# A change to a kernel

A Trainium2 kernel in raw Bass. Each change is traced through the code before it is run; then its result is given, and at the end why.

## The inputs

From the reference program:

~~~python
kernel_name = 'mk_lm_tower_d1_tok_ids512_r4_755688'
~~~

The reference program's inputs, by name, type and shape:

~~~text
x: int32 [32, 512]
L0_tok_pos_table: float32 [512, 128]
L0_tok_nest_table: float32 [16, 128]
L0_tok_seg_table: float32 [8, 128]
L0_tok_W: float32 [384, 128]
L0_attn_qkv_w: float32 [384, 128]
L0_attn_qkv_b: float32 [384]
L0_attn_out_w: float32 [128, 128]
L0_attn_out_b: float32 [128]
L0_ffn_gate_w: float32 [4, 128]
L0_ffn_thr_w: float32 [1, 128]
L0_ffn_fc1_w: float32 [4, 128, 128]
L0_ffn_lora_A: float32 [4, 128, 16]
L0_ffn_lora_B: float32 [4, 16, 128]
L0_ffn_fc2_w: float32 [4, 128, 128]
~~~

## The kernel

This version passes the check below. Parts that the changes do not touch are left out, as marked.

~~~python
from contextlib import ExitStack
import concourse.bass as bass
from concourse import mybir
ALU = mybir.AluOpType
ACT = mybir.ActivationFunctionType
AX = mybir.AxisListType
F32 = mybir.dt.float32
BF16 = mybir.dt.bfloat16
I32 = mybir.dt.int32
P = 128
NSEQ, S = 32, 512
NT = S // P
NH, HC = 8, 16
NE, NR = 4, 16
Q = 32
NNEST, NSEG = 16, 8
SEGROW = 64
HOT = 96
STK = 6 * HC
KROWS = STK + 3 * NH
SLOTS = 16
WREP = 1
TILES = NH * NT
MSTART = 8
RING, MIX = 3, 4
U = 4
HB, H2 = 5, 2
PE_ORDER = [("max", 0), ("scores", 0), ("product", 0), ("scores", 1), ("max", 1), ("values", 0)]
PRODUCTS = [
    ("project", -2), ("v", 3), ("q", 3), ("low", -3), ("k", 3), ("xn2T", -2), ("out", -3), ("gates", -2),
    ("turn_gates", -2), ("fc1_0", -2), ("fc1_1", -2), ("embed", 4), ("mT", 1), ("fc1_2", -2), ("fc1_3", -2), ("none", None),
]
BESIDE = {3: 3, 7: 7, 11: 12}
ACT_WORK = [
    (2, 1, "v", 3, 0), (4, 0, "ctx", -1, 1), (5, 1, "qk", 3, 0), (5, 2, "xn2T", -2, 0), (6, 2, "qk", 3, 1),
    (8, 0, "gates", -2, 0), (9, 0, "gate_exp", -2, 0), (9, 1, "relu", -2, 0), (10, 1, "relu", -2, 1),
    (12, 0, "mT", 1, 0), (12, 0, "ctx", 0, 0), (12, 1, "wT", -2, 0), (13, 1, "relu", -2, 2), (14, 1, "relu", -2, 3),
]
DVE_WORK = [
    (0, 1, "add_attention", -2, 0), (1, 0, "stats2", -2, 0), (1, 1, "stats2", -2, 1), (2, 0, "moments2", -2, 0),
    (2, 1, "add_qk", 3, 0), (4, 0, "weigh", -3, 0), (5, 0, "add_qk", 3, 1), (6, 1, "finish", -3, 0), (7, 1, "invert_den", -1, 0),
    (8, 1, "gate", -2, 0), (9, 1, "gate", -2, 1), (9, 2, "hot", 4, 0), (10, 0, "gate", -2, 2), (10, 0, "gate", -2, 3),
    (11, 1, "add_pos", 4, 0), (12, 0, "stats1", 4, 0), (12, 1, "stats1", 4, 1), (13, 0, "moments1", 4, 0),
]
POOL_WORK = [
    ("add_bias", 3, 0), ("rstd2", -2, 0), ("norm2", -2, 0), ("scale", 3, 0), ("scale", 3, 1),
    ("second", 3, 0), ("residual", 3, 0), ("third", 3, 0), ("second", 3, 1), ("residual", 3, 1), ("third", 3, 1),
    ("v", 3, 0), ("normalise", -1, 0), ("rstd1", 4, 0),
]
SP_WORK = [
    ("ids", 4, 0), ("den_out", -1, 1), ("den_in", -1, 0), ("piece", 3, (0, 0)), ("piece", 3, (0, 1)),
    ("out", -3, 0), ("rden_out", -1, 0), ("piece", 3, (0, 2)), ("piece", 3, (1, 0)), ("rden_in", -1, 0),
    ("piece", 3, (1, 1)), ("piece", 3, (1, 2)), ("den_out", 0, 0), ("max_in", 1, 0), ("weights_out", -2, 0),
    ("rstd_out", 4, 0), ("weights_in", -2, 0), ("rstd_in", 4, 0), ("stack", 3, 0), ("stack", 3, 1),
]
EPS = 1e-5
QSCALE = HC ** -0.5
STACK = [(0, 0, 3), (3 * HC, 1, 2), (5 * HC, 2, 1)]
def tower(nc, x, posT, catT, consts, ident, tokW, qkvT, qkb, bv, ob, woT, wo_q, gateT, fc1T, loA, loBT, fc2T, out):
    ids_dram = nc.dram_tensor("ids_dram", (NSEQ, 2, S), BF16, kind="Internal").ap()
    stack_dram = nc.dram_tensor("stack_dram", (2, HC, 3, NH, S), BF16, kind="Internal").ap()
    den_dram = nc.dram_tensor("den_dram", (NH, S), F32, kind="Internal").ap()
    rden_dram = nc.dram_tensor("rden_dram", (2, 4, 2, S), F32, kind="Internal").ap()
    rstd_dram = nc.dram_tensor("rstd_dram", (S,), F32, kind="Internal").ap()
    w_dram = nc.dram_tensor("w_dram", (NE, WREP, S), F32, kind="Internal").ap()
    with ExitStack() as ctx:
        def sb(name, shape, dt=F32):
            return ctx.enter_context(nc.sbuf_tensor(name, shape, dt))
        def sem(name):
            return ctx.enter_context(nc.semaphore(name))
        sc = ctx.enter_context(nc.psum_tensor("sc", [P, RING, S], F32))
        pv = ctx.enter_context(nc.psum_tensor("pv", [P, S], F32))
        mix = ctx.enter_context(nc.psum_tensor("mix", [P, MIX, S], F32))
        def aux(name, n=NT):
            bank = mix[:, (3 * [p for p, _ in PRODUCTS].index(name) + 1) % MIX]
            return bank if n == 1 else bank.rearrange("p (j n) -> p j n", j=n)
        def max_bank(m):
            return mix[:, (3 * ((MSTART + m // 2) % SLOTS) + 2 * (m % 2)) % MIX]
# ... lines 79 to 83 left out
        id32 = sb("id32", [P, P])
# ... lines 85 to 103 left out
        minus_half = sb("minus_half", [P, NT])
        eps_sb = sb("eps_sb", [P, NT])
        after = sb("after", [P, 1])
# ... lines 107 to 109 left out
        tab = [probs[0:HOT, 5, 0, :], probs[0:HOT, 5, 1, :], probs[0:HOT, 7, 0, :], probs[0:HOT, 7, 1, :]]
        tab16 = probs[0:HOT, 3, 1, :].bitcast(BF16).rearrange("p (i n) -> p i n", i=2)
        ids_b = sb("ids_b", [HOT, S], BF16)
        onehot = sb("onehot", [HOT, S], BF16)
        h_sb = sb("h_sb", [P, NT, P])
        hb_sb = sb("hb_sb", [P, HB, NT, P])
        bn1 = sb("bn1", [P, NT, 6])
        mv1 = sb("mv1", [P, NT, 2])
        ve1 = sb("ve1", [P, NT])
        rstd1 = sb("rstd1", [P, NT])
        rstdb = sb("rstdb", [P, S])
        v32 = sb("v32", [P, NT, NH, HC])
        qk32 = sb("qk32", [P, 2, S])
        qkr = sb("qkr", [P, 2, S])
        pieces = sb("pieces", [P, 2, 3, S], BF16)
        vals = sb("vals", [P, U, NT, NH, Q])
        qstk = sb("qstk", [P, U, NH, S], BF16)
        kstk = sb("kstk", [P, U, NH, S], BF16)
        negmax = sb("negmax", [P, NH, NT])
        mres = sb("mres", [P, NT, NH])
        mpc = sb("mpc", [P, NT, 3, NH], BF16)
        mT = sb("mT", [3 * NH, S], BF16)
# ... lines 132 to 139 left out
        mv2 = sb("mv2", [P, NT, 2])
        ve2 = sb("ve2", [P, NT])
        rstd2 = sb("rstd2", [P, NT])
        xn2 = sb("xn2", [P, NT, P])
        xn2T = sb("xn2T", [P, S])
# ... lines 145 to 148 left out
        gden = sb("gden", [P, NT, 2])
        grec = sb("grec", [P, NT, 2])
        gsm = sb("gsm", [P, NT, NE])
        gad = sb("gad", [P, NT, NE])
        gsel = sb("gsel", [P, NT, NE])
        wsum = sb("wsum", [P, NT])
        wsafe = sb("wsafe", [P, NT])
        wrec = sb("wrec", [P, NT])
        wts = sb("wts", [P, 2 * NT, NE])
        wT = sb("wT", [NT * NE, P])
        wrow = sb("wrow", [P, S])
        hid = sb("hid", [P, NE, S])
        low = sb("low", [P, S])
        centre = hid[:, 0, 384:512]
        qkvT_sb = hid[:, 0, 0:384].rearrange("p (i n) -> p i n", i=3)
        qkvC = hid[:, 1, 0:384].rearrange("p (i n) -> p i n", i=3)
        posWT = hid[:, 2, :]
        catWT = hid[:, 3, 0:HOT]
        out_sb = sb("out_sb", [P, NT, P])
# ... lines 168 to 176 left out
        s_table = sem("s_table")
        s_idsout = sem("s_idsout")
        s_const = sem("s_const")
        s_pconst = sem("s_pconst")
        s_ids = sem("s_ids")
        s_hot = sem("s_hot")
        s_embmm, s_h, s_hb = sem("s_embmm"), sem("s_h"), sem("s_hb")
        s_bn1, s_mv1, s_ve1, s_rstd1 = (sem(n) for n in ("s_bn1", "s_mv1", "s_ve1", "s_rstd1"))
        s_rstdout, s_rstdin = sem("s_rstdout"), sem("s_rstdin")
        s_centre, s_foldmm, s_fold, s_fold2mm, s_pos = (sem(n) for n in ("s_centre", "s_foldmm", "s_fold", "s_fold2mm", "s_pos"))
        s_raw, s_scaled = sem("s_raw"), sem("s_scaled")
        s_v32, s_vpos = sem("s_v32"), sem("s_vpos")
        s_qmm, s_kmm, s_vmm = sem("s_qmm"), sem("s_kmm"), sem("s_vmm")
        s_qk32 = sem("s_qk32")
        s_v = sem("s_v")
        s_pc0, s_res0, s_pc1, s_pc2 = sem("s_pc0"), sem("s_res0"), sem("s_pc1"), sem("s_pc2")
        s_pcout = [sem(f"s_pcout{a}") for a in "qk"]
        s_stk = [sem(f"s_stk{a}") for a in "qk"]
        s_mxmm, s_max = sem("s_mxmm"), sem("s_max")
# ... lines 196 to 203 left out
        s_bn2, s_mv2, s_ve2, s_rstd2, s_xn2 = sem("s_bn2"), sem("s_mv2"), sem("s_ve2"), sem("s_rstd2"), sem("s_xn2")
# ... lines 205 to 210 left out
        s_wTmm, s_wT, s_wout, s_win = sem("s_wTmm"), sem("s_wT"), sem("s_wout"), sem("s_win")
        s_fc1mm, s_hid = sem("s_fc1mm"), sem("s_hid")
        s_lomm, s_low = sem("s_lomm"), sem("s_low")
        s_outmm, s_out, s_store = sem("s_outmm"), sem("s_out"), sem("s_store")
        def upto(eng, s, b, per=1, k=None):
            k = per if k is None else k
            if isinstance(b, int):
                value = min(per * b + k, per * NSEQ)
                if value > 0:
                    eng.wait_ge(s, value)
            else:
                eng.wait_ge(s, b * per + k)
        def ring_free(eng, s, b, i):
            upto(eng, s, b, TILES, i - RING + 1 if i >= RING else min(i - 1, 0))
        def runs(b):
            return not isinstance(b, int) or 0 <= b < NSEQ
        def steps(eng, step):
            for t in range(-4, NSEQ + 3):
                step(t, t % U)
        block = ctx.enter_context(nc.Block())
        @block.sync
        def _(sp):
            sp.dma_start(xi, x).then_inc(s_x, 16)
            for dst, src in [(posT_sb, posT), (tokW_sb[:], tokW), (catT_sb[:], catT), (const_sb[:], consts), (id32[:], ident)]:
                sp.dma_start(dst, src).then_inc(s_emb_w, 16)
            sp.wait_ge(s_idset, 2)
            sp.dma_start(ids_dram, ids_sb[:]).then_inc(s_idsout, 16)
# ... lines 238 to 241 left out
            def load_ids(b):
                upto(sp, s_hot, b - 1)
                sp.dma_start(ids_b[0:SEGROW, :], ids_dram[b, 0].partition_broadcast(SEGROW)).then_inc(s_ids, 16)
                sp.dma_start(ids_b[SEGROW:HOT, :], ids_dram[b, 1].partition_broadcast(HOT - SEGROW)).then_inc(s_ids, 16)
            def store_piece(b, side, p):
                upto(sp, (s_pc0, s_pc1, s_pc2)[p], b, 2, side + 1)
                if p == 0:
                    upto(sp, s_stk[side], b - 1, 48)
                sp.dma_start(stack_dram[side, :, p].rearrange("c h s -> h c s"),
                             pieces[:, side, p, :]).then_inc(s_pcout[side], 16)
            def load_qstack(b, u):
                upto(sp, s_pcout[0], b, 48)
                upto(sp, s_score, b - U, TILES)
                for row, p, n in STACK:
                    sp.dma_start(qstk[row:row + n * HC, u, :, :],
                                 stack_dram[0, :, p].unsqueeze(1).broadcast_to([HC, n, NH, S])).then_inc(s_stk[0], 16)
            def load_kstack(b, u):
                upto(sp, s_pcout[1], b, 48)
                upto(sp, s_score, b - U, TILES)
                for row, _, n in STACK:
                    sp.dma_start(kstk[row:row + n * HC, u, :, :], stack_dram[1, :, 0:n]).then_inc(s_stk[1], 16)
            def store_den(b, g, u):
                upto(sp, s_ctx, b, 2, g + 1)
                upto(sp, s_denin, b - 1, 16)
                row = (HC, 0)[g]
                sp.dma_start(den_dram[4 * g:4 * g + 4], ctx_sb[row:P:Q, u % 2, g, :]).then_inc(s_denout, 16)
            def store_weights(b):
                upto(sp, s_wT, b)
                upto(sp, s_win, b - 1, 16)
                for r in range(WREP):
                    sp.dma_start(w_dram[:, r].rearrange("e (j n) -> j e n", n=P), wT[:]).then_inc(s_wout, 16)
            def load_max(b, u):
                upto(sp, s_mT, b)
                sp.dma_start(qstk[STK:KROWS, u, :, :],
                             mT[:].unsqueeze(1).broadcast_to([3 * NH, NH, S])).then_inc(s_mrow, 16)
            def load_den(b):
                upto(sp, s_denout, b, 32)
                upto(sp, s_rden, b - 1)
                sp.dma_start(den[:], den_dram.rearrange("h (k s) -> (h k) s", s=Q)).then_inc(s_denin, 16)
            def store_rden(b):
                for g in range(2):
                    upto(sp, s_rdin[g], b - 1, 16)
                upto(sp, s_rden, b)
                for g in range(2):
                    sp.dma_start(rden_dram[g, :, g].rearrange("q (k s) -> q k s", s=Q),
                                 rden[64 * g:64 * g + 64, :]).then_inc(s_rdout, 16)
            def load_rden(b):
                for g in range(2):
                    upto(sp, s_ctxh, b - 1, 2, g + 1)
                    if g == 0:
                        upto(sp, s_rdout, b, 32)
                    sp.dma_start(rdenb[:, g, :],
                                 rden_dram[g].rearrange("q a s -> (q a) s").unsqueeze(1).broadcast_to([8, HC, S])
                                 ).then_inc(s_rdin[g], 16)
            def store_rstd(b):
                upto(sp, s_rstd1, b)
                upto(sp, s_rstdin, b - 1, 16)
                sp.dma_start(rstd_dram.rearrange("(j p) -> p j", p=P), rstd1[:],
                             allow_slow_non_contiguous=True).then_inc(s_rstdout, 16)
            def load_rstd(b):
                upto(sp, s_scaled, b - 1, 2)
                upto(sp, s_rstdout, b, 16)
                sp.dma_start(rstdb[:], rstd_dram.partition_broadcast(P)).then_inc(s_rstdin, 16)
            def load_weights(b):
                upto(sp, s_low, b - 1)
                upto(sp, s_wout, b, 16 * WREP)
                sp.dma_start(wrow[:], w_dram.rearrange("e r s -> (e r) s").unsqueeze(1).broadcast_to([NE * WREP, Q // WREP, S])
                             ).then_inc(s_win, 16)
            def store_out(b):
                upto(sp, s_out, b)
                sp.dma_start(out[b].rearrange("(j p) d -> p j d", p=P), out_sb[:]).then_inc(s_store, 16)
            work = {
# ... lines 314 to 327 left out
            def step(t, u):
                for name, ahead, part in SP_WORK:
                    if runs(t + ahead):
                        work[name](t + ahead, (u + ahead) % U, part)
            nc.disable_value_cache = True
            steps(sp, step)
            nc.disable_value_cache = False
            sp.wait_ge(s_store, 16 * NSEQ)
        @block.gpsimd
        def _(pool):
            for v in range(U):
                pool.memset(vals[:, v, :, 0:4, HC:Q], 1.0).then_inc(s_pconst, 1)
                pool.memset(vals[:, v, :, 4:NH, 0:HC], 1.0).then_inc(s_pconst, 1)
            def rstd(b, mv, ve, rs, s_mv, s_ve, s_rs):
                upto(pool, s_mv, b, NT)
                pool.tensor_tensor(ve[:], mv[:, :, 1], eps_sb[:], ALU.add).then_inc(s_ve, 1)
                upto(pool, s_ve, b)
                pool.tensor_tensor(rs[:], ve[:], minus_half[:], ALU.pow).then_inc(s_rs, 1)
            def rstd_first(b):
                upto(pool, s_v, b - 1, 2)
                upto(pool, s_rstdout, b - 1, 16)
                rstd(b, mv1, ve1, rstd1, s_mv1, s_ve1, s_rstd1)
            def rstd_second(b):
                upto(pool, s_xn2, b - 1)
                rstd(b, mv2, ve2, rstd2, s_mv2, s_ve2, s_rstd2)
            def add_bias(b, u):
                upto(pool, s_h, b)
                upto(pool, s_h2, b - HB)
                pool.tensor_tensor(hb_sb[:, b % HB], h_sb[:], obias[:].unsqueeze(1).broadcast_to([P, NT, P]),
                                   ALU.add).then_inc(s_hb, 1)
            def residual(b, side):
                upto(pool, s_pc0, b, 2, side + 1)
                pool.tensor_tensor(qkr[:, side, :], qk32[:, side, :], pieces[:, side, 0, :],
                                   ALU.subtract).then_inc(s_res0, 1)
            def second(b, side):
                upto(pool, s_pc0, b, 2, side + 1)
                upto(pool, s_pcout[side], b - 1, 48)
                pool.tensor_tensor(pieces[:, side, 1, :], qk32[:, side, :], pieces[:, side, 0, :],
                                   ALU.subtract).then_inc(s_pc1, 1)
            def norm2(b, u):
                upto(pool, s_mv2, b, NT)
                upto(pool, s_xn2Tmm, b - 1)
                pool.tensor_tensor(xn2[:], h2[:, b % H2], mv2[:, :, 0:1].broadcast_to([P, NT, P]),
                                   ALU.subtract).then_inc(s_hc2, 1)
                upto(pool, s_rstd2, b)
                upto(pool, s_hc2, b)
                pool.tensor_tensor(xn2[:], xn2[:], rstd2[:].unsqueeze(2).broadcast_to([P, NT, P]),
                                   ALU.mult).then_inc(s_xn2, 1)
            def third(b, side):
                upto(pool, s_pc1, b, 2, side + 1)
                upto(pool, s_res0, b, 2, side + 1)
                upto(pool, s_pcout[side], b - 1, 48)
                pool.tensor_tensor(pieces[:, side, 2, :], qkr[:, side, :], pieces[:, side, 1, :],
                                   ALU.subtract).then_inc(s_pc2, 1)
            def scale(b, side):
                upto(pool, s_rstdin, b, 16)
                upto(pool, s_raw, b, 2, side + 1)
                pool.tensor_tensor(qk32[:, side, :], qk32[:, side, :], rstdb[:], ALU.mult).then_inc(s_scaled, 1)
            def value(b, u):
                upto(pool, s_v32, b)
                pool.tensor_tensor(v32[:], v32[:], posV[:].rearrange("p j (h c) -> p j h c", h=NH),
                                   ALU.add).then_inc(s_vpos, 1)
                upto(pool, s_vpos, b)
                upto(pool, s_rstd1, b)
                upto(pool, s_pv, b - U, 8)
                for g, col in ((0, 0), (1, HC)):
                    pool.tensor_tensor(vals[:, u, :, 4 * g:4 * g + 4, col:col + HC], v32[:, :, 4 * g:4 * g + 4],
                                       rstd1[:].unsqueeze(2).unsqueeze(3).broadcast_to([P, NT, 4, HC]),
                                       ALU.mult).then_inc(s_v, 1)
            def normalise(b, u):
                for g in range(2):
                    upto(pool, s_rdin[g], b, 16)
                    pool.tensor_tensor(ctxh[:, g, :], ctx_sb[:, u % 2, g, :], rdenb[:, g, :],
                                       ALU.mult).then_inc(s_ctxh, 1)
                upto(pool, s_ctxh, b, 2)
                upto(pool, s_projmm, b - 1)
                pool.tensor_tensor(ctxn[:], ctxh[:, 0, :], ctxh[:, 1, :], ALU.add).then_inc(s_ctxn, 1)
# ... lines 405 to 419 left out
            def step(t, u):
                for name, ahead, part in POOL_WORK:
                    if runs(t + ahead):
                        work[name](t + ahead, (u + ahead) % U, part)
            steps(pool, step)
        @block.scalar
        def _(act):
# ... lines 427 to 434 left out
            act.wait_ge(s_foldmm, 1)
            act.copy(posWT, sc[:, 0]).then_inc(s_fold, 1)
            act.wait_ge(s_foldmm, 2)
            act.copy(catWT, sc[:, 1, 0:HOT]).then_inc(s_fold, 1)
            act.wait_ge(s_foldmm, 3)
            act.mul(qkvC[:, 0], sc[:, 2, 0:P], QSCALE).then_inc(s_fold, 1)
            act.copy(qkvC[:, 1:3], sc[:, 2, P:3 * P].rearrange("p (i n) -> p i n", i=2)).then_inc(s_fold, 1)
            for side in range(2):
                act.wait_ge(s_fold2mm, 2 + side)
                act.copy(posQK[:, side, :], sc[:, 1 + side]).then_inc(s_pos, 1)
            act.wait_ge(s_fold2mm, 4)
            act.copy(posV[:], mix[:, 3].rearrange("p (j n) -> p j n", j=NT)).then_inc(s_pos, 1)
            act.wait_ge(s_const, 4)
            for u in range(1, U):
                act.dma_start(kstk[STK:KROWS, u, :, :], kstk[STK:KROWS, 0, :, :]).then_inc(s_heads, 16)
            def exp(b, i):
                c = i // 2
                upto(act, s_score, b, TILES, i + 1)
                if i % 8 == 0:
                    upto(act, s_pv, b, 8, 2 * (c // 4) - 2)
                act.activation(probs[:, c % 8, i % 2], sc[:, i % RING], ACT.Exp).then_inc(s_exp, 1)
            def copy_qk(b, side):
                upto(act, s_scaled, b, 2, side + 1)
                act.activation(qk32[:, side, :], qk32[:, side, :], ACT.Identity,
                               bias=(qb_sb[:], qkb_sb[:, 1:2])[side]).then_inc(s_qk32, 1)
                upto(act, s_qk32, b, 2, side + 1)
                upto(act, s_pcout[side], b - 1, 48)
                act.copy(pieces[:, side, 0, :], qk32[:, side, :]).then_inc(s_pc0, 1)
            def copy_v(b):
                upto(act, s_vmm, b)
                upto(act, s_v, b - 1, 2)
                act.copy(v32[:], aux("v", 1).rearrange("p (j h c) -> p j h c", j=NT, h=NH)).then_inc(s_v32, 1)
            def copy_mT(b):
                upto(act, s_mTmm, b)
                upto(act, s_mrow, b - 1, 16)
                act.copy(mT[:], aux("mT", 1)[0:3 * NH]).then_inc(s_mT, 1)
            def copy_ctx(b, g, u):
                upto(act, s_pv, b, 8, 4 * g + 4)
                upto(act, s_ctxh, b - 2, 2, g + 1)
                upto(act, s_denout, b - 2, 32)
                act.copy(ctx_sb[:, u % 2, g, :], pv[:]).then_inc(s_ctx, 1)
            def copy_xn2T(b):
                upto(act, s_xn2Tmm, b)
                upto(act, s_fc1mm, b - 1, NE)
                act.copy(xn2T[:], aux("xn2T", 1)).then_inc(s_xn2T, 1)
            def copy_gates(b):
                upto(act, s_gatmm, b)
                upto(act, s_turnmm, b - 1)
                act.copy(gat[:], aux("gates", 1)[:, 0:P]).then_inc(s_gat, 1)
            def gate_exp(b):
                upto(act, s_gate, b, 13, 3)
                upto(act, s_gate, b - 1, 13, 7)
                act.activation(lexp[:], lsub[:], ACT.Exp).then_inc(s_gexp, 1)
            def copy_wT(b):
                upto(act, s_wTmm, b)
                upto(act, s_wout, b - 1, 16 * WREP)
                act.copy(wT[:], aux("mT", 1)[Q:Q + NT * NE, 0:P]).then_inc(s_wT, 1)
            def relu(b, e):
                upto(act, s_fc1mm, b, NE, e + 1)
                upto(act, s_lomm, b - 1)
                act.activation(hid[:, e, :], aux(f"fc1_{e}", 1), ACT.Relu).then_inc(s_hid, 1)
            work = {
                "qk": lambda b, u, side: copy_qk(b, side),
                "v": lambda b, u, _: copy_v(b),
                "xn2T": lambda b, u, _: copy_xn2T(b),
                "relu": lambda b, u, e: relu(b, e),
                "wT": lambda b, u, _: copy_wT(b),
                "mT": lambda b, u, _: copy_mT(b),
                "ctx": lambda b, u, g: copy_ctx(b, g, u),
                "gates": lambda b, u, _: copy_gates(b),
                "gate_exp": lambda b, u, _: gate_exp(b),
            }
            def step(t, u):
                for c in range(SLOTS):
                    for place in range(3):
                        for name, ahead, part in [w[2:] for w in ACT_WORK if w[:2] == (c, place)]:
                            if runs(t + ahead):
                                work[name](t + ahead, (u + ahead) % U, part)
                        if place < 2 and runs(t):
                            exp(t, 2 * c + place)
            steps(act, step)
        @block.tensor
        def _(pe):
# ... lines 518 to 521 left out
            pe.matmul(mix[0:SEGROW, 1, 0:P], catT_sb[:, 0:SEGROW], tokW_sb[:, 1, :], start=True, stop=True)
            pe.matmul(mix[SEGROW:HOT, 1, 0:P], catT_sb[:, SEGROW:HOT], tokW_sb[:, 2, :], start=True, stop=True).then_inc(s_setmm, 1)
            pe.matmul(sc[:, 0], tokW_sb[:, 0, :], posT_sb, start=True, stop=True).then_inc(s_foldmm, 1)
            pe.matmul(sc[:, 1, 0:SEGROW], tokW_sb[:, 1, :], catT_sb[:, 0:SEGROW], start=True, stop=True)
            pe.matmul(sc[:, 1, SEGROW:HOT], tokW_sb[:, 2, :], catT_sb[:, SEGROW:HOT], start=True, stop=True).then_inc(s_foldmm, 1)
            pe.wait_ge(s_w, 16 * 11)
            pe.wait_ge(s_centre, 1)
            pe.matmul(sc[:, 2, 0:3 * P], centre, qkvT_sb.rearrange("p i n -> p (i n)"), start=True, stop=True).then_inc(s_foldmm, 1)
            for e in range(NE):
                mm = pe.matmul(mix[Q * e:Q * e + Q, 2, 0:P], loBT_sb[:, e, :], fc2T_sb[:, e, :], start=True, stop=True)
            mm.then_inc(s_setmm, 1)
            pe.matmul(pv[:, 0:P], bv_sb[:].broadcast_to([P, P]), woT_sb[:], start=True, stop=False)
            pe.wait_ge(s_const, 1)
            pe.matmul(pv[:, 0:P], ones_sb[:], ob_sb[:], start=False, stop=True).then_inc(s_setmm, 1)
            pe.wait_ge(s_fold, 4)
            pe.matmul(sc[0:HOT, 0, 0:3 * P], catWT, qkvC.rearrange("p i n -> p (i n)"), start=True, stop=True).then_inc(s_fold2mm, 1)
            for side in range(2):
                pe.matmul(sc[:, 1 + side], qkvC[:, side], posWT, start=True, stop=True).then_inc(s_fold2mm, 1)
            for j in range(NT):
                mm = pe.matmul(mix[:, 3, j * P:(j + 1) * P], posWT[:, j * P:(j + 1) * P], qkvC[:, 2], start=True, stop=True)
# ... lines 542 to 547 left out
            def scores_T(b, i, u):
                c, g = i // 2, i // 16
                half, h = c // 4 % 2, 4 * g + c % 4
                j = 2 * half + i % 2
                if i == 0:
                    upto(pe, s_mrow, b, 16)
                if i == 0 and isinstance(b, int) and b == 0:
                    pe.wait_ge(s_const, 4)
                    pe.wait_ge(s_heads, 16 * (U - 1))
                ring_free(pe, s_exp, b, i)
                pe.matmul(sc[:, i % RING, :], kstk[0:KROWS, u, h, j * P:(j + 1) * P],
                          qstk[0:KROWS, u, h, :], start=True, stop=True).then_inc(s_score, 1)
            def values(b, r, jj, u):
                g, half = r // 2, r % 2
                if r == 0 and jj == 0:
                    upto(pe, s_v, b, 2)
                if jj == 0:
                    upto(pe, s_exp, b, TILES, 8 * r + 8)
                    if half == 0:
                        upto(pe, s_ctx, b, 2, g)
                for i in range(4):
                    mm = pe.matmul(pv[Q * i:Q * i + Q, :], vals[:, u, 2 * half + jj, 4 * g + i, :],
                                   probs[:, 4 * (r % 2) + i, jj, :],
                                   start=(half == 0 and jj == 0), stop=(half == 1 and jj == 1))
                mm.then_inc(s_pv, 1)
            def scores(b, m, u):
                h, j = m // NT, m % NT
                if m == 0:
                    for side in range(2):
                        upto(pe, s_stk[side], b, 48)
                pe.matmul(max_bank(m), qstk[0:STK, u, h, j * P:(j + 1) * P],
                          kstk[0:STK, u, h, :], start=True, stop=True).then_inc(s_mxmm, 1)
            def embed(b):
                upto(pe, s_hot, b)
                for j in range(NT):
                    mm = pe.matmul(aux("embed")[:, j, :], onehot[:, j * P:(j + 1) * P], table[:, 0], start=True, stop=True)
                mm.then_inc(s_embmm, 1)
            def turn(b, name, src, ready, n_ready, signal):
                upto(pe, ready, b, n_ready)
                for j in range(NT):
                    mm = pe.transpose(aux(name)[:, j, :], src[:, j, :], id32[:])
                mm.then_inc(signal, 1)
            def qk(b, side):
                upto(pe, s_hot, b)
                pe.matmul(aux("qk"[side], 1), table[:, 1 + side], onehot[:], start=True, stop=True).then_inc((s_qmm, s_kmm)[side], 1)
            def v(b):
                upto(pe, s_hot, b)
                for j in range(NT):
                    mm = pe.matmul(aux("v")[:, j, :], onehot[:, j * P:(j + 1) * P], table[:, 3], start=True, stop=True)
                mm.then_inc(s_vmm, 1)
            def turn_max(b):
                upto(pe, s_mp, b, 4)
                for j in range(NT):
                    mm = pe.matmul(aux("mT")[0:3 * NH, j, :], mpc[:, j].rearrange("p a h -> p (a h)"), id16[:],
                                   start=True, stop=True)
                mm.then_inc(s_mTmm, 1)
            def project(b):
                upto(pe, s_ctxn, b)
                for j in range(NT):
                    mm = pe.matmul(aux("project")[:, j, :], ctxn[:, j * P:(j + 1) * P], wo_q_sb[:], start=True, stop=True)
                mm.then_inc(s_projmm, 1)
            def gates(b):
                upto(pe, s_xn2T, b)
                for j in range(NT):
                    mm = pe.matmul(aux("gates", 1)[Q * j:Q * j + Q, 0:P], gateT_sb[:], xn2T[:, j * P:(j + 1) * P],
                                   start=True, stop=True)
                mm.then_inc(s_gatmm, 1)
            def turn_gates(b):
                upto(pe, s_gat, b)
                pe.transpose(aux("turn_gates", 1)[:, 0:P], gat[:], id32[:]).then_inc(s_turnmm, 1)
            def fc1(b, e):
                upto(pe, s_xn2T, b)
                pe.matmul(aux(f"fc1_{e}", 1), fc1T_sb[:, e, :], xn2T[:], start=True, stop=True).then_inc(s_fc1mm, 1)
            def low_rank(b):
                upto(pe, s_hid, b, NE)
                for e in range(NE):
                    mm = pe.matmul(aux("low", 1)[Q * e:Q * e + Q], loA_sb[:, e, :], hid[:, e, :], start=True, stop=True)
                mm.then_inc(s_lomm, 1)
            def turn_weights(b):
                upto(pe, s_gate, b, 13)
                pe.matmul(aux("mT", 1)[Q:2 * Q, 0:P], wts[:].rearrange("p j e -> p (j e)"), id32[:],
                          start=True, stop=True).then_inc(s_wTmm, 1)
            def experts_out(b):
                upto(pe, s_low, b)
                for j in range(NT):
                    mm = pe.matmul(aux("out")[:, j, :], low[:, j * P:(j + 1) * P], exp_w[:], start=True, stop=True)
                mm.then_inc(s_outmm, 1)
            products = {
                "q": (lambda b: qk(b, 0), (s_raw, 2, 1)),
                "k": (lambda b: qk(b, 1), (s_raw, 2, 2)),
                "v": (v, (s_v32, 1, 1)),
                "xn2T": (lambda b: turn(b, "xn2T", xn2, s_xn2, 1, s_xn2Tmm), (s_xn2T, 1, 1)),
# ... lines 640 to 648 left out
                "project": (project, (s_h2, 1, 1)),
                "out": (experts_out, (s_out, 1, 1)),
            }
            def mix_user(t, n):
                t, c, kind = t + n // (3 * SLOTS), n // 3 % SLOTS, n % 3
                if kind == 1:
                    name, ahead = PRODUCTS[c]
                    if name == "none":
                        return -1, (s_h, 1, 1)
                    if name == "mT" and runs(t - 2):
                        return t - 2, (s_wT, 1, 1)
                    return t + ahead, products[name][1]
                return t + (2 if c >= MSTART else 1), (s_max, TILES, 2 * ((c - MSTART) % SLOTS) + kind // 2 + 1)
            def mix_free(t, n):
                for before in range(n - MIX, -6 * SLOTS, -MIX):
                    b, (read, per, k) = mix_user(t, before)
                    if runs(b):
                        upto(pe, read, b, per, k)
                        return
            def row_tile(t, u, c, i):
                ahead = 2 if c >= MSTART else 1
                if runs(t + ahead):
                    mix_free(t, 3 * c + 2 * i)
                    scores(t + ahead, 2 * ((c - MSTART) % SLOTS) + i, (u + ahead) % U)
            def product(t, c):
                name, ahead = PRODUCTS[c]
                if name == "none":
                    return
                if runs(t + ahead):
                    mix_free(t, 3 * c + 1)
                    products[name][0](t + ahead)
                if name == "mT" and runs(t - 2):
                    if not runs(t + ahead):
                        mix_free(t, 3 * c + 1)
                    turn_weights(t - 2)
            def step(t, u):
                for c in range(SLOTS):
                    for what, i in PE_ORDER:
                        beside = BESIDE.get(c) if what == "values" else None
                        if beside is not None:
                            product(t, beside)
                        if what == "scores" and runs(t):
                            scores_T(t, 2 * c + i, u)
                        if what == "max":
                            row_tile(t, u, c, i)
                        if what == "product" and c not in BESIDE.values():
                            product(t, c)
                        if what == "values" and c % 2 == 1:
                            r, jj = c // 4 - 1, c // 2 % 2
                            if r >= 0 and runs(t):
                                values(t, r, jj, u)
                            if r < 0 and runs(t - 1):
                                values(t - 1, 3, jj, (u - 1) % U)
            nc.disable_value_cache = True
            steps(pe, step)
            nc.disable_value_cache = False
        @block.vector
        def _(dve):
            n_set = [0]
            def link(ins):
                n_set[0] += 1
                ins.then_inc(s_set, 1)
                dve.wait_ge(s_set, n_set[0])
# ... lines 712 to 731 left out
            dve.wait_ge(s_emb_w, 16 * 5)
            dve.tensor_copy(id16[:], id32[:]).then_inc(s_const, 1)
            dve.tensor_scalar(centre, id32[:], -1.0 / P, None, ALU.add).then_inc(s_centre, 1)
            dve.memset(eps_sb[:], EPS)
            dve.memset(minus_half[:], -0.5).then_inc(s_const, 1)
            dve.wait_ge(s_setmm, 1)
            dve.tensor_copy(posW[:], mix[:, 0].rearrange("p (j n) -> p j n", j=NT)).then_inc(s_setcp, 1)
# ... lines 739 to 751 left out
            link(dve.tensor_scalar(tab[3], tab16[:, 0, :], const_sb[0:HOT, 1:2], None, ALU.mult))
            link(dve.scalar_tensor_tensor(tab[0], tab16[:, 1, :], const_sb[0:HOT, 2:3], tab[3], ALU.mult, ALU.add))
            dve.scalar_tensor_tensor(table[:].rearrange("p i n -> p (i n)"), tab[2], const_sb[0:HOT, 3:4], tab[0],
                                     ALU.mult, ALU.add).then_inc(s_table, 1)
            dve.tensor_copy(kstk[STK:KROWS, 0, :, :],
                            const_sb[STK:KROWS, 4:4 + NH].unsqueeze(2).broadcast_to([3 * NH, NH, S])).then_inc(s_const, 1)
            def hot(b):
                upto(dve, s_ids, b, 32)
                upto(dve, s_embmm, b - 1)
                upto(dve, s_kmm, b - 1)
                dve.tensor_scalar(onehot[:], ids_b[:], const_sb[0:HOT, 0:1], None, ALU.is_equal).then_inc(s_hot, 1)
            def add_pos(b):
                upto(dve, s_embmm, b)
                upto(dve, s_hb, b - 1)
                upto(dve, s_bn1, b - 1, NT)
                dve.tensor_tensor(h_sb[:], aux("embed"), posW[:], ALU.add).then_inc(s_h, 1)
            def add_qk(b, side):
                upto(dve, (s_qmm, s_kmm)[side], b)
                upto(dve, s_pc1, b - 1, 2, side + 1)
                upto(dve, s_res0, b - 1, 2, side + 1)
                dve.tensor_tensor(qk32[:, side, :], aux("qk"[side], 1), posQK[:, side, :], ALU.add).then_inc(s_raw, 1)
            def stats(b, src, bn, s_src, s_bn, half):
                upto(dve, s_src, b)
                for j in (2 * half, 2 * half + 1):
                    dve.bn_stats(bn[:, j, :], src[:, j, :]).then_inc(s_bn, 1)
            def moments(b, bn, mv, s_bn, s_mv):
                upto(dve, s_bn, b, NT)
                dve.memset(after[:], 0.0)
                for j in range(NT):
                    dve.bn_aggr(mv[:, j, :], bn[:, j, :]).then_inc(s_mv, 1)
            def row_max(b, m):
                upto(dve, s_mxmm, b, 32, m + 1)
                dve.tensor_reduce(negmax[:, m // NT, m % NT:m % NT + 1], max_bank(m), AX.X, ALU.max,
                                  negate=True).then_inc(s_max, 1)
            def cut_max(b):
                nm = negmax[:].rearrange("p h j -> p j h")
                upto(dve, s_max, b, 32)
                upto(dve, s_mTmm, b - 1)
                dve.tensor_copy(mpc[:, :, 0, :], nm).then_inc(s_mp, 1)
                upto(dve, s_mp, b, 4, 1)
                dve.tensor_tensor(mres[:], nm, mpc[:, :, 0, :], ALU.subtract).then_inc(s_mp, 1)
                upto(dve, s_mp, b, 4, 2)
                dve.tensor_copy(mpc[:, :, 1, :], mres[:]).then_inc(s_mp, 1)
                upto(dve, s_mp, b, 4, 3)
                dve.tensor_tensor(mpc[:, :, 2, :], mres[:], mpc[:, :, 1, :], ALU.subtract).then_inc(s_mp, 1)
            def invert_den(b):
                upto(dve, s_denin, b, 16)
                upto(dve, s_rdout, b - 1, 16)
                dve.reciprocal(rden[:], den[:]).then_inc(s_rden, 1)
            def add_attention(b, u):
                upto(dve, s_projmm, b)
                upto(dve, s_hb, b)
                upto(dve, s_hc2, b - H2)
                dve.tensor_tensor(h2[:, b % H2], aux("project"), hb_sb[:, b % HB], ALU.add).then_inc(s_h2, 1)
            def gate_first(b):
                upto(dve, s_turnmm, b)
                logit = aux("turn_gates", 1)[:, 0:P].rearrange("p (j q) -> p j q", q=Q)
                dve.tensor_reduce(lmax[:], logit[:, :, 0:NE], AX.X, ALU.max).then_inc(s_gate, 1)
                dve.tensor_scalar(lsub[:, :, NE:NE + 1], logit[:, :, NE:NE + 1], -1.0, 87.0,
                                  ALU.mult, ALU.min).then_inc(s_gate, 1)
                upto(dve, s_gate, b, 13, 1)
                dve.tensor_tensor(lsub[:, :, 0:NE], logit[:, :, 0:NE], lmax[:].unsqueeze(2).broadcast_to([P, NT, NE]),
                                  ALU.subtract).then_inc(s_gate, 1)
# ... lines 815 to 826 left out
            def gate_third(b):
                upto(dve, s_gate, b, 13, 8)
                dve.tensor_scalar(gsel[:], gad[:], 0.0, None, ALU.max).then_inc(s_gate, 1)
                upto(dve, s_gate, b, 13, 9)
                dve.tensor_reduce(wsum[:], gsel[:], AX.X, ALU.add).then_inc(s_gate, 1)
            def gate_fourth(b):
                upto(dve, s_gate, b, 13, 10)
                dve.scalar_tensor_tensor(wsafe[:], wsum[:], 0.0, wsum[:], ALU.is_equal, ALU.add).then_inc(s_gate, 1)
                upto(dve, s_gate, b, 13, 11)
                dve.reciprocal(wrec[:], wsafe[:]).then_inc(s_gate, 1)
                upto(dve, s_gate, b, 13, 12)
                upto(dve, s_wTmm, b - 1)
                dve.tensor_tensor(wts[:, 0:NT], gsel[:], wrec[:].unsqueeze(2).broadcast_to([P, NT, NE]),
                                  ALU.mult).then_inc(s_gate, 1)
            def weigh(b):
                upto(dve, s_lomm, b)
                upto(dve, s_win, b, 16)
                upto(dve, s_outmm, b - 1)
                dve.tensor_tensor(low[:], aux("low", 1), wrow[:], ALU.mult).then_inc(s_low, 1)
            def finish(b, u):
                upto(dve, s_outmm, b)
                upto(dve, s_store, b - 1, 16)
                dve.tensor_tensor(out_sb[:], aux("out"), h2[:, b % H2], ALU.add).then_inc(s_out, 1)
            def tile_max(t, c, i):
                ahead = 2 if c >= MSTART else 1
                if runs(t + ahead):
                    row_max(t + ahead, 2 * ((c - MSTART) % SLOTS) + i)
# ... lines 854 to 867 left out
            def step(t, u):
                for c in range(SLOTS):
                    if c == MSTART and runs(t + 1):
                        cut_max(t + 1)
                    for place in range(3):
                        for name, ahead, part in [w[2:] for w in DVE_WORK if w[:2] == (c, place)]:
                            if runs(t + ahead):
                                work[name](t + ahead, (u + ahead) % U, part)
                        if place < 2:
                            tile_max(t, c, place)
            steps(dve, step)
_INS = ["x", "posT", "catT", "consts", "ident", "tokW", "qkvT", "qkb", "bv", "ob", "woT", "wo_q", "gateT", "fc1T",
        "loA", "loBT", "fc2T"]
def kernel(**inputs):
# ... lines 882 to 920 left out
    args = [nc.dram_tensor(f"in_{k}", arrays[f"in_{k}"].shape, mybir.dt.from_np(arrays[f"in_{k}"].dtype),
                           kind="ExternalInput").ap() for k in _INS]
    args.append(nc.dram_tensor("out", (NSEQ, S, P), F32, kind="ExternalOutput").ap())
# ... lines 924 to 927 left out
~~~

## The check

Each version is built for the chip and then run in the instruction-level simulator with its race detector on. The run must end, and the outputs must be finite and agree with the reference within bounds. A version can fail by a data race, a semaphore race, a deadlock, NaN or inf, wrong values, a read of memory that it has not written, or a refusal by the build. The simulator fills memory that was never written with NaN and refuses most reads of bytes that still belong to an earlier tile.

## Change 1, to the kernel above

~~~diff
--- before.py
+++ after.py
@@ -27,31 +27,33 @@
 HB, H2 = 5, 2
 PE_ORDER = [("max", 0), ("scores", 0), ("product", 0), ("scores", 1), ("max", 1), ("values", 0)]
 PRODUCTS = [
-    ("project", -2), ("v", 3), ("q", 3), ("low", -3), ("k", 3), ("xn2T", -2), ("out", -3), ("gates", -2),
-    ("turn_gates", -2), ("fc1_0", -2), ("fc1_1", -2), ("embed", 4), ("mT", 1), ("fc1_2", -2), ("fc1_3", -2), ("none", None),
+    ("project", -2), ("embed", 4), ("fc1_3", -3), ("low", -3), ("none", None), ("xn2T", -2), ("out", -3), ("gates", -2),
+    ("turn_gates", -2), ("q", 4), ("fc1_0", -2), ("mT", 1), ("fc1_1", -2), ("k", 4), ("fc1_2", -2), ("v", 4),
 ]
-BESIDE = {3: 3, 7: 7, 11: 12}
+BESIDE = (3, 7, 11)
 ACT_WORK = [
-    (2, 1, "v", 3, 0), (4, 0, "ctx", -1, 1), (5, 1, "qk", 3, 0), (5, 2, "xn2T", -2, 0), (6, 2, "qk", 3, 1),
-    (8, 0, "gates", -2, 0), (9, 0, "gate_exp", -2, 0), (9, 1, "relu", -2, 0), (10, 1, "relu", -2, 1),
-    (12, 0, "mT", 1, 0), (12, 0, "ctx", 0, 0), (12, 1, "wT", -2, 0), (13, 1, "relu", -2, 2), (14, 1, "relu", -2, 3),
+    (1, 2, "qk", 3, 0), (2, 2, "relu", -3, 3), (3, 1, "qk", 3, 1), (4, 0, "ctx", -1, 1), (5, 2, "xn2T", -2, 0),
+    (8, 0, "gates", -2, 0), (9, 0, "gate_exp", -2, 0), (10, 1, "relu", -2, 0),
+    (12, 0, "mT", 1, 0), (12, 0, "ctx", 0, 0), (12, 1, "wT", -2, 0), (12, 1, "rT", 4, 0), (13, 0, "relu", -2, 1),
+    (14, 1, "relu", -2, 2), (15, 2, "v", 4, 0),
 ]
 DVE_WORK = [
     (0, 1, "add_attention", -2, 0), (1, 0, "stats2", -2, 0), (1, 1, "stats2", -2, 1), (2, 0, "moments2", -2, 0),
-    (2, 1, "add_qk", 3, 0), (4, 0, "weigh", -3, 0), (5, 0, "add_qk", 3, 1), (6, 1, "finish", -3, 0), (7, 1, "invert_den", -1, 0),
-    (8, 1, "gate", -2, 0), (9, 1, "gate", -2, 1), (9, 2, "hot", 4, 0), (10, 0, "gate", -2, 2), (10, 0, "gate", -2, 3),
-    (11, 1, "add_pos", 4, 0), (12, 0, "stats1", 4, 0), (12, 1, "stats1", 4, 1), (13, 0, "moments1", 4, 0),
+    (2, 1, "add_pos", 4, 0), (3, 0, "stats1", 4, 0), (3, 1, "stats1", 4, 1), (4, 0, "weigh", -3, 0),
+    (5, 0, "moments1", 4, 0), (6, 1, "finish", -3, 0), (7, 1, "invert_den", -1, 0),
+    (8, 1, "gate", -2, 0), (9, 1, "gate", -2, 1), (10, 0, "gate", -2, 2), (10, 0, "gate", -2, 3),
+    (10, 1, "add_qk", 4, 0), (14, 0, "add_qk", 4, 1), (15, 2, "hot", 5, 0),
 ]
 POOL_WORK = [
-    ("add_bias", 3, 0), ("rstd2", -2, 0), ("norm2", -2, 0), ("scale", 3, 0), ("scale", 3, 1),
-    ("second", 3, 0), ("residual", 3, 0), ("third", 3, 0), ("second", 3, 1), ("residual", 3, 1), ("third", 3, 1),
-    ("v", 3, 0), ("normalise", -1, 0), ("rstd1", 4, 0),
+    ("scale", 3, 0), ("add_bias", 3, 0), ("scale", 3, 1), ("rstd2", -2, 0), ("norm2", -2, 0),
+    ("second", 3, 0), ("residual", 3, 0), ("third", 3, 0), ("rstd1", 4, 0),
+    ("second", 3, 1), ("residual", 3, 1), ("third", 3, 1), ("normalise", -1, 0), ("v", 3, 0),
 ]
 SP_WORK = [
-    ("ids", 4, 0), ("den_out", -1, 1), ("den_in", -1, 0), ("piece", 3, (0, 0)), ("piece", 3, (0, 1)),
-    ("out", -3, 0), ("rden_out", -1, 0), ("piece", 3, (0, 2)), ("piece", 3, (1, 0)), ("rden_in", -1, 0),
-    ("piece", 3, (1, 1)), ("piece", 3, (1, 2)), ("den_out", 0, 0), ("max_in", 1, 0), ("weights_out", -2, 0),
-    ("rstd_out", 4, 0), ("weights_in", -2, 0), ("rstd_in", 4, 0), ("stack", 3, 0), ("stack", 3, 1),
+    ("ids", 5, 0), ("piece", 3, (0, 0)), ("piece", 3, (1, 0)), ("den_out", -1, 1), ("piece", 3, (0, 1)), ("den_in", -1, 0),
+    ("piece", 3, (0, 2)), ("out", -3, 0), ("piece", 3, (1, 1)), ("rden_out", -1, 0), ("piece", 3, (1, 2)),
+    ("rden_in", -1, 0), ("den_out", 0, 0), ("max_in", 1, 0), ("weights_out", -2, 0), ("rstd_out", 4, 0),
+    ("weights_in", -2, 0), ("rstd_in", 4, 0), ("stack", 3, 0), ("stack", 3, 1),
 ]
 EPS = 1e-5
 QSCALE = HC ** -0.5
@@ -61,7 +63,7 @@
     stack_dram = nc.dram_tensor("stack_dram", (2, HC, 3, NH, S), BF16, kind="Internal").ap()
     den_dram = nc.dram_tensor("den_dram", (NH, S), F32, kind="Internal").ap()
     rden_dram = nc.dram_tensor("rden_dram", (2, 4, 2, S), F32, kind="Internal").ap()
-    rstd_dram = nc.dram_tensor("rstd_dram", (S,), F32, kind="Internal").ap()
+    rstd_dram = nc.dram_tensor("rstd_dram", (NT, P), F32, kind="Internal").ap()
     w_dram = nc.dram_tensor("w_dram", (NE, WREP, S), F32, kind="Internal").ap()
     with ExitStack() as ctx:
         def sb(name, shape, dt=F32):
@@ -116,7 +118,7 @@
         bn1 = sb("bn1", [P, NT, 6])
         mv1 = sb("mv1", [P, NT, 2])
         ve1 = sb("ve1", [P, NT])
-        rstd1 = sb("rstd1", [P, NT])
+        rstd1 = sb("rstd1", [P, 2, NT])
         rstdb = sb("rstdb", [P, S])
         v32 = sb("v32", [P, NT, NH, HC])
         qk32 = sb("qk32", [P, 2, S])
@@ -155,7 +157,8 @@
         wsafe = sb("wsafe", [P, NT])
         wrec = sb("wrec", [P, NT])
         wts = sb("wts", [P, 2 * NT, NE])
-        wT = sb("wT", [NT * NE, P])
+        turned = sb("turned", [Q + NT, P])
+        wT, rT = turned[0:NT * NE, :], turned[Q:Q + NT, :]
         wrow = sb("wrow", [P, S])
         hid = sb("hid", [P, NE, S])
         low = sb("low", [P, S])
@@ -183,6 +186,7 @@
         s_embmm, s_h, s_hb = sem("s_embmm"), sem("s_h"), sem("s_hb")
         s_bn1, s_mv1, s_ve1, s_rstd1 = (sem(n) for n in ("s_bn1", "s_mv1", "s_ve1", "s_rstd1"))
         s_rstdout, s_rstdin = sem("s_rstdout"), sem("s_rstdin")
+        s_rTmm, s_rT = sem("s_rTmm"), sem("s_rT")
         s_centre, s_foldmm, s_fold, s_fold2mm, s_pos = (sem(n) for n in ("s_centre", "s_foldmm", "s_fold", "s_fold2mm", "s_pos"))
         s_raw, s_scaled = sem("s_raw"), sem("s_scaled")
         s_v32, s_vpos = sem("s_v32"), sem("s_vpos")
@@ -225,7 +229,7 @@
         def runs(b):
             return not isinstance(b, int) or 0 <= b < NSEQ
         def steps(eng, step):
-            for t in range(-4, NSEQ + 3):
+            for t in range(-5, NSEQ + 3):
                 step(t, t % U)
         block = ctx.enter_context(nc.Block())
         @block.sync
@@ -269,7 +273,7 @@
                 upto(sp, s_wT, b)
                 upto(sp, s_win, b - 1, 16)
                 for r in range(WREP):
-                    sp.dma_start(w_dram[:, r].rearrange("e (j n) -> j e n", n=P), wT[:]).then_inc(s_wout, 16)
+                    sp.dma_start(w_dram[:, r].rearrange("e (j n) -> j e n", n=P), wT).then_inc(s_wout, 16)
             def load_max(b, u):
                 upto(sp, s_mT, b)
                 sp.dma_start(qstk[STK:KROWS, u, :, :],
@@ -294,14 +298,13 @@
                                  rden_dram[g].rearrange("q a s -> (q a) s").unsqueeze(1).broadcast_to([8, HC, S])
                                  ).then_inc(s_rdin[g], 16)
             def store_rstd(b):
-                upto(sp, s_rstd1, b)
+                upto(sp, s_rT, b)
                 upto(sp, s_rstdin, b - 1, 16)
-                sp.dma_start(rstd_dram.rearrange("(j p) -> p j", p=P), rstd1[:],
-                             allow_slow_non_contiguous=True).then_inc(s_rstdout, 16)
+                sp.dma_start(rstd_dram, rT).then_inc(s_rstdout, 16)
             def load_rstd(b):
                 upto(sp, s_scaled, b - 1, 2)
                 upto(sp, s_rstdout, b, 16)
-                sp.dma_start(rstdb[:], rstd_dram.partition_broadcast(P)).then_inc(s_rstdin, 16)
+                sp.dma_start(rstdb[:], rstd_dram.rearrange("j p -> (j p)").partition_broadcast(P)).then_inc(s_rstdin, 16)
             def load_weights(b):
                 upto(sp, s_low, b - 1)
                 upto(sp, s_wout, b, 16 * WREP)
@@ -342,14 +345,14 @@
                 upto(pool, s_mv, b, NT)
                 pool.tensor_tensor(ve[:], mv[:, :, 1], eps_sb[:], ALU.add).then_inc(s_ve, 1)
                 upto(pool, s_ve, b)
-                pool.tensor_tensor(rs[:], ve[:], minus_half[:], ALU.pow).then_inc(s_rs, 1)
+                pool.tensor_tensor(rs, ve[:], minus_half[:], ALU.pow).then_inc(s_rs, 1)
             def rstd_first(b):
-                upto(pool, s_v, b - 1, 2)
-                upto(pool, s_rstdout, b - 1, 16)
-                rstd(b, mv1, ve1, rstd1, s_mv1, s_ve1, s_rstd1)
+                upto(pool, s_v, b - 2, 2)
+                upto(pool, s_rTmm, b - 2)
+                rstd(b, mv1, ve1, rstd1[:, b % 2], s_mv1, s_ve1, s_rstd1)
             def rstd_second(b):
                 upto(pool, s_xn2, b - 1)
-                rstd(b, mv2, ve2, rstd2, s_mv2, s_ve2, s_rstd2)
+                rstd(b, mv2, ve2, rstd2[:], s_mv2, s_ve2, s_rstd2)
             def add_bias(b, u):
                 upto(pool, s_h, b)
                 upto(pool, s_h2, b - HB)
@@ -392,7 +395,7 @@
                 upto(pool, s_pv, b - U, 8)
                 for g, col in ((0, 0), (1, HC)):
                     pool.tensor_tensor(vals[:, u, :, 4 * g:4 * g + 4, col:col + HC], v32[:, :, 4 * g:4 * g + 4],
-                                       rstd1[:].unsqueeze(2).unsqueeze(3).broadcast_to([P, NT, 4, HC]),
+                                       rstd1[:, b % 2].unsqueeze(2).unsqueeze(3).broadcast_to([P, NT, 4, HC]),
                                        ALU.mult).then_inc(s_v, 1)
             def normalise(b, u):
                 for g in range(2):
@@ -488,7 +491,11 @@
             def copy_wT(b):
                 upto(act, s_wTmm, b)
                 upto(act, s_wout, b - 1, 16 * WREP)
-                act.copy(wT[:], aux("mT", 1)[Q:Q + NT * NE, 0:P]).then_inc(s_wT, 1)
+                act.copy(wT, aux("mT", 1)[Q:Q + NT * NE, 0:P]).then_inc(s_wT, 1)
+            def copy_rT(b):
+                upto(act, s_rTmm, b)
+                upto(act, s_rstdout, b - 1, 16)
+                act.copy(rT, aux("mT", 1)[2 * Q:2 * Q + NT, 0:P]).then_inc(s_rT, 1)
             def relu(b, e):
                 upto(act, s_fc1mm, b, NE, e + 1)
                 upto(act, s_lomm, b - 1)
@@ -499,6 +506,7 @@
                 "xn2T": lambda b, u, _: copy_xn2T(b),
                 "relu": lambda b, u, e: relu(b, e),
                 "wT": lambda b, u, _: copy_wT(b),
+                "rT": lambda b, u, _: copy_rT(b),
                 "mT": lambda b, u, _: copy_mT(b),
                 "ctx": lambda b, u, g: copy_ctx(b, g, u),
                 "gates": lambda b, u, _: copy_gates(b),
@@ -627,6 +635,10 @@
                 upto(pe, s_gate, b, 13)
                 pe.matmul(aux("mT", 1)[Q:2 * Q, 0:P], wts[:].rearrange("p j e -> p (j e)"), id32[:],
                           start=True, stop=True).then_inc(s_wTmm, 1)
+            def turn_rstd(b):
+                upto(pe, s_rstd1, b)
+                pe.matmul(aux("mT", 1)[2 * Q:2 * Q + NT, 0:P], rstd1[:, b % 2], id32[:],
+                          start=True, stop=True).then_inc(s_rTmm, 1)
             def experts_out(b):
                 upto(pe, s_low, b)
                 for j in range(NT):
@@ -655,6 +667,8 @@
                     name, ahead = PRODUCTS[c]
                     if name == "none":
                         return -1, (s_h, 1, 1)
+                    if name == "mT" and runs(t + 4):
+                        return t + 4, (s_rT, 1, 1)
                     if name == "mT" and runs(t - 2):
                         return t - 2, (s_wT, 1, 1)
                     return t + ahead, products[name][1]
@@ -674,24 +688,28 @@
                 name, ahead = PRODUCTS[c]
                 if name == "none":
                     return
-                if runs(t + ahead):
+                if name == "mT":
+                    if runs(t + 1) or runs(t - 2) or runs(t + 4):
+                        mix_free(t, 3 * c + 1)
+                    if runs(t + 1):
+                        turn_max(t + 1)
+                    if runs(t - 2):
+                        turn_weights(t - 2)
+                    if runs(t + 4):
+                        turn_rstd(t + 4)
+                elif runs(t + ahead):
                     mix_free(t, 3 * c + 1)
                     products[name][0](t + ahead)
-                if name == "mT" and runs(t - 2):
-                    if not runs(t + ahead):
-                        mix_free(t, 3 * c + 1)
-                    turn_weights(t - 2)
             def step(t, u):
                 for c in range(SLOTS):
                     for what, i in PE_ORDER:
-                        beside = BESIDE.get(c) if what == "values" else None
-                        if beside is not None:
-                            product(t, beside)
+                        if what == "values" and c in BESIDE:
+                            product(t, c)
                         if what == "scores" and runs(t):
                             scores_T(t, 2 * c + i, u)
                         if what == "max":
                             row_tile(t, u, c, i)
-                        if what == "product" and c not in BESIDE.values():
+                        if what == "product" and c not in BESIDE:
                             product(t, c)
                         if what == "values" and c % 2 == 1:
                             r, jj = c // 4 - 1, c // 2 % 2
@@ -758,7 +776,7 @@
             def hot(b):
                 upto(dve, s_ids, b, 32)
                 upto(dve, s_embmm, b - 1)
-                upto(dve, s_kmm, b - 1)
+                upto(dve, s_vmm, b - 1)
                 dve.tensor_scalar(onehot[:], ids_b[:], const_sb[0:HOT, 0:1], None, ALU.is_equal).then_inc(s_hot, 1)
             def add_pos(b):
                 upto(dve, s_embmm, b)
~~~

### Trace

1. The diff in order.
- PRODUCTS is reordered: embed at c=1, fc1_3 at 2 (ahead -3), none at 4, q at 9 (ahead 4), mT at 11, k at 13 (4), v at 15 (4). BESIDE becomes a tuple (3, 7, 11).
- ACT_WORK, DVE_WORK, POOL_WORK and SP_WORK are reordered; "rT" is added, "hot" and "ids" move to ahead 5, "add_qk" and ACT "v" to ahead 4.
- rstd_dram becomes (NT, P); rstd1 becomes [P, 2, NT]; wT and rT become slices of `turned` [36, P].
- New semaphores s_rTmm, s_rT. Steps start at -5.
- store_rstd, load_rstd, rstd_first, value, copy_wT, copy_rT, turn_rstd, mix_user, product and hot's wait change.

2. Mix banks. Product c uses bank (3c+1)%4; maxima use 3c and 3c+2. `aux` looks the name up in PRODUCTS: embed n=4 bank 0; fc1_3 n=7 bank 3; low n=10 bank 2; q n=28 bank 0; mT n=34 bank 2; k n=40 bank 0; v n=46 bank 2. A step has 48 uses, a multiple of 4, so the bank holds from step to step. mix_free waits for use n-4, provided its reader is the last one of that bank.

3. Does mix_user name the right reader for each product? The names q, k, v map to `(s_raw, 2, 1)`, `(s_raw, 2, 2)`, `(s_v32, 1, 1)` with b = t+4. DVE add_qk 0 then 1 gives 2b+1, 2b+2. fc1_3 ahead -3: its entry is in the left-out part; relu counts per=NE on s_hid, so k=e+1 fits if relu order is 0,1,2,3 per sequence. ACT: relu(-2) parts 0,1,2 at c=10,13,14, then relu(-3) part 3 at c=2 of the next step, same sequence. The order holds.

4. Does relu 3 at c=2 precede low? PE's fc1_3 at c=2 then low at c=3 with b=t-3, waiting s_hid 4(b+1). ACT relu 3 sits at (2, 2), after exp(t,5). PE's low is in the c=3 "values" place, after scores 6 and 7, whose ring_free needs exp 3 and 4. No cycle there: exp 5 needs score 5, issued at c=2. fc1_3 reads xn2T of b=t-3: copy_xn2T(b+1) at t, c=5, waits `upto(act, s_fc1mm, b - 1, NE)`, met at c=2 of the same step. Closed. relu(b,0) waits s_lomm b-1, met at c=3, before c=10. Closed.

5. The none slot is c=4, n=13, bank 1. mix_user returns -1, so the loop skips to n-8 for successors. n=17 (c=5 kind 2) with before=13 skipped goes to 9 (c=3 kind 0, max). Closed.

6. The mT bank, n=34, bank 2, has three users: mT rows 0:24, weights rows 32:64, rstd rows 64:68. Issue order in product: turn_max, turn_weights, turn_rstd, after one mix_free. Writes stay in separate quadrants, each `start=True`, which clears bits only by bank × quadrant. May PE write quadrants 1 and 2 while ACT reads quadrant 0? The PSUM page of the Trainium skill says that different quadrants of one bank may be accessed at the same time. Closed. Is turn_rstd's operand legal? lhsT [128,4] fp32, id32 [128,128], output 4 rows at start partition 64. Legal.

7. The next user of bank 2 is n=38 (c=12 kind 2). It waits mix_user(34): s_rT of t+4 if runs. ACT order at (12,0) mT, ctx, then (12,1) wT, then rT. ACT is strict FIFO, rT last, so rT's completion covers the earlier two reads. If t+4 ≥ 32, wT is named; at the tail t=28..33 that is the last reader. For t=-4..0, rT exists. At t=-5, t+4=-1, t+1 negative; nothing runs. Closed.

8. Does the wait before mT cover its bank? n=34's before=30 is c=10 kind 0, max. Fine. Is a deadlock possible: PE at c=11 "values" place (product before values) waits s_gate b=t-2 and s_rstd1 b=t+4 and s_mp b=t+1. DVE: cut_max(t+1) at c=8; gate at 8, 9, 10 before (10,1) add_qk. gate third and fourth are at (10,0). gate_first needs turnmm, PE c=8; gate_exp at ACT (9,0). ACT (9,0) precedes exp 18, which needs score 18 at c=9. DVE's tile_max at c=10 needs PE max up to c=10, issued before c=11. Closed.

9. s_rstd1(t+4) on Pool: item 9, after third(t+3,0). Pool earlier items: scale(t+3,0) needs s_rstdin(t+3) and s_raw(t+3) of 1. The rstd load is the SP work of step t-1; raw is DVE at t-1. Pool add_bias(t+3) needs s_h from t-1. norm2(t-2) needs mv2, DVE c=2. second(t+3,0) needs s_pc0, from ACT qk at (1,2), which waits s_scaled, given by step t-1's load. third needs s_pcout of b-1. rstd1 needs mv1(t+4), DVE c=5. All precede c=11.

10. Does the rstd chain cross a step correctly? SP in step t: rstd_out(t+4) waits s_rT(t+4) after ACT (12,1). SP before it: weights_out, max_in. load_rstd(t+4) waits s_scaled 2(t+4), done in Pool step t. load_kstack(t+3) waits s_pcout and s_score(t-1). In the next step, scale (ahead 3) uses the same b. Closed.

11. qk32 now spans steps: add_qk(t+4, 0) at DVE (10,1) overwrites qk32[:,0] while b-1=t+3 is in use. Its waits are `s_pc1, b - 1` and `s_res0, b - 1`; copy_qk's pc0 read precedes pc1. Side 0 needs second and residual (t+3,0), early Pool. Side 1 at (14,0) needs residual(t+3,1), the eleventh Pool item. Pool's item 9 needs only DVE c=5. s_res0 counts 2b+side+1 in Pool order side 0, side 1: consistent.
PE: q at c=9 requires mix_free and s_hot(t+4), hot being issued at t-1 as ahead 5. k at c=13 writes bank 0; n=44 (c=14 kind 2) waits s_raw 2(b+1), DVE (14,0). DVE's (14,0) precedes tile_max(14). PE max 0 at c=14 is n=42. Closed.

12. onehot: hot(t+5) at DVE (15,2) waits s_embmm(t+4), at PE c=1, and s_vmm(t+4), at PE c=15. PE is in order, so v's completion covers q and k. Closed. ids(t+5) on SP first waits s_hot(t+4), from step t-1. Closed.
v at c=15: before is n=42, a max. ACT copy_v(t+4) at (15,2) waits `s_v, b - 1` = s_v(t+3): Pool's last item in step t. value(t+3) needs s_v32(t+3), from t-1; normalise before it needs s_rdin(t-1), SP early. s_pv(t-1) is needed at b-U: PE c=3. Closed.

13. rstd1 double buffer: rstd_first(b) waits s_v b-2 and s_rTmm b-2; slot b%2 was last used by b-2. value(b=t+3) reads slot (t+3)%2 while rstd1(t+4) fills the other. Is ve1 single? ve1(b)'s earlier read by pow(b-1) on Pool is followed by many instructions, including transitively ordered work: pow(b-1) gives s_rstd1, then PE rTmm, ACT, SP, s_rstdin, and scale(b-1) waited on it. Closed.
mv1 is rewritten by moments(b+1): DVE has no printed s_ve1 wait in `moments`; work entries are left out. Transitively, moments1(t+4) at c=5 of step t versus Pool's read of mv1(t+3) in step t-1: DVE's add_pos(t+4) waits s_hb(t+3), whose add_bias is Pool item 2 of step t, after scale(t+3,0), which waits s_rstdin(t+3), itself after ve1 and pow of t+3. Ordered.

14. add_pos(t+4) at DVE (2,1) waits s_hb(t+3): Pool item 2, behind scale(t+3,0), which needs the t-1 load. PE embed at c=1 with reader s_h: n=4, next n=8 (c=2 kind 2). DVE's add_pos (2,1) precedes tile_max(2,1). Pool's scale needs s_rstdin(t+3) from SP at t-1, before `stack`. Closed. hb_sb ring: HB=5, b-5 with add_bias(t+3) waiting s_h2(t-2), DVE (0,1) before. PE project c=0 → fine.

15. pieces: copy_qk(t+3) waits s_pcout[side] b-1 at 48, in SP step t-1. SP order now interleaves: piece(0,0), piece(1,0), den_out(-1,1), piece(0,1), ... s_pcout is per side. piece(1,0) waits s_pc0 2b+2, ACT (3,1); den_out(-1,1) waits ctx at ACT (4,0), after. piece(1,1) waits pc1 side 1: Pool after rstd1(t+4), needing DVE c=5. SP's rden_out waits s_rden, DVE (7,1), after. DVE finish(6,1) waits the store of b-1; closed. DVE (4,0) weigh waits s_win of t-3, from step t-1.

16. Is store_piece's reuse of stack_dram covered? p==0 waits s_stk b-1 at 48; the p=1, 2 stores follow that wait on the same queue. Closed.

17. `turned`: wT partitions 0:16, rT 32:36. ACT reads PSUM at partition 64 and writes at 32; legal starts. copy_rT waits s_rstdout b-1. store_rstd waits s_rstdin(b-1) before overwriting rstd_dram; s_rstdin waits then order reads. wts has 2*NT*NE=32 columns, unchanged. The rstd_dram row-major layout is j*128+p, matching rstdb. fp32 identity matmul carries rstd as the others do.

18. Prologue: t=-5 gives hot(0), ids(0); ids_dram is ready through s_idsout, whose wait is left out. hot(0) is DVE at t=-5 after its own setup; table was built by DVE earlier. PE's q(0) at t=-4 writes mix bank 0, and v(0) bank 2: do setup readers of mix finish? mix[:,3] is read by ACT into posV, mix[:,0:3] by DVE before s_table and hot. Bank 3's first user is a max or fc1_3; copy_v(0) follows posV on ACT. The first max on bank 3 comes at t=-2, after v(0)'s reader at t=-4 has counted. posQK for add_qk(0) at t=-4: DVE's wait on s_pos is not printed; formerly t=-3 with the same lines. Pool's posV wait is carried by s_v32, ACT being in order. The tabs live in probs, first written at t=0. qkvC and posWT in hid are rewritten only by relu at t=2. For posQK, the left-out DVE lines could hold the wait; ordering also needs PE's scores banks, which stay unused until t=0.

19. Tail: t=34 gives b=t-3=31 for fc1_3, low, out; relu(31,3) runs. At t=33 fc1_0..2(31). The sums close.

20. Weighing. The riskiest new access is turn_rstd's third use of the mT bank; `return t + 4, (s_rT, 1, 1)` with ACT's order wT then rT closes it. The cross-step qk32 rewrite is closed by `s_pc1` and `s_res0`. No fault is found in the printed lines; the forecast is a pass, with doubt left on the unprinted setup waits.

Verdict before the run: it passes the check (chance of passing: 77 in 100).

### Result

The version passed the check.

## Why change 1 passed

A near version deadlocked:

~~~text
DeadlockException: Deadlock detected!
simulate(): machine quiescent with 12 timeline(s) still parked — deadlock:
  Core 0: PE waits for DVE, DVE waits for PE.
  Core 0: PE is stuck at I-7789 (Matmult, kernel.py:586): s_raw (Sem131) is 4 and must be >= 5. DVE I-15655 (TensorTensor, kernel.py:790) would add 1, but comes 2 instructions after I-15651, where DVE is stuck; 59 more instructions would add to it.
  Core 0: DVE is stuck at I-15651 (TensorReduce, kernel.py:802): s_mxmm (Sem148) is 5 and must be >= 6. PE I-7789 (Matmult, kernel.py:586) would add 1, but PE is stuck at it; 1018 more instructions would add to it.
[cut]
~~~

From that version to this one:

~~~diff
--- before.py
+++ after.py
@@ -43,5 +43,5 @@
     (5, 0, "moments1", 4, 0), (6, 1, "finish", -3, 0), (7, 1, "invert_den", -1, 0),
     (8, 1, "gate", -2, 0), (9, 1, "gate", -2, 1), (10, 0, "gate", -2, 2), (10, 0, "gate", -2, 3),
-    (11, 0, "add_qk", 4, 0), (14, 0, "add_qk", 4, 1), (15, 2, "hot", 5, 0),
+    (10, 1, "add_qk", 4, 0), (14, 0, "add_qk", 4, 1), (15, 2, "hot", 5, 0),
 ]
 POOL_WORK = [
~~~

A tight place is the release of q's PSUM bank. `("q", 4)` is now product 9, use 28, mix bank 0. The next use of that bank is 32, the second maximum of c=10, and `mix_free` makes PE wait there for `(s_raw, 2, 1)`. The engine that raises `s_raw`, DVE, also takes the maxima in order. `add_qk` side 0 must therefore stand in DVE's list before `tile_max(10, 1)`. The entry `(10, 1, "add_qk", 4, 0)` does: in `step` the work of a place runs before its `tile_max`.

The near version had `(11, 0, "add_qk", 4, 0)`, after that maximum. Its message fits t=-2. PE is parked at the maximum matmul for `s_raw` >= 5, which is 2·2+1 for b=2. DVE is parked at the reduce for `s_mxmm` >= 6, tile m=5 of b=0, which that same matmul would raise. The add sits two DVE instructions later, so neither can move. The rule comes from the code, and the message confirms the pair.

Side 1 is placed alike: k is use 40, use 44 waits for it, and `(14, 0, "add_qk", 4, 1)` precedes both maxima of c=14.

On a chip. No chip run of this version is shown, and a pass in the simulator leaves that open.

The trace in hindsight. The forecast was right, but the decisive reason is only half there. Step 11 applied the right test to k ("n=44 (c=14 kind 2) waits s_raw") and never to q, whose use 28 is waited on by use 32; step 8 passed the c=10 maxima without that wait. Step 20's "riskiest new access" was turn_rstd, while the near run shows q's release was a tight one.

Step 11's "Pool's item 9 needs only DVE c=5" is false: `rstd_first` also waits on `s_v` and `s_rTmm` of b-2, both given in earlier steps. Step 12's "SP early" is false: `rden_in` is twelfth of twenty, behind `piece` (1, 2), which needs Pool's twelfth item; normalise is the thirteenth, so no cycle.

Step 9's "given by step t-1's load" is false as written: `s_scaled` is raised by Pool's own `scale`, the first item of step t for side 0, which waits for that load; the order it argues still holds.

Step 18 rested on left-out lines for `posQK` and `ids_dram`; the pass settles those for the simulator only.

To carry over. When a product moves to another slot of a rotating PSUM bank ring, find the next use of its bank and check that the releasing read stands, in its engine's list, before any instruction that waits on that next use; do it for every moved product.
